# A change to a kernel

A Trainium2 kernel in raw Bass for eight cores. Each change is traced through the code before it is run; then its result is given, and at the end why.

## The inputs

From the reference program:

~~~python
kernel_name = 'mk_xattn_seq_d4_seqx_r4_b9c2e9'
~~~

The reference program's inputs, by name, type and shape, before any split over the cores:

~~~text
x: float32 [8, 256, 256]
ctx_768: float32 [8, 77, 192]
mask_BxS2_if1: int32 [8, 77]
L0_xattn_ln1_g: float32 [256]
L0_xattn_ln1_b: float32 [256]
L0_xattn_ln2_g: float32 [256]
L0_xattn_ln2_b: float32 [256]
L0_xattn_ln3_g: float32 [256]
L0_xattn_ln3_b: float32 [256]
L0_xattn_sa_wq: float32 [256, 1024]
L0_xattn_sa_wk: float32 [256, 1024]
L0_xattn_sa_wv: float32 [256, 1024]
L0_xattn_sa_wo: float32 [1024, 256]
L0_xattn_sa_bo: float32 [256]
L0_xattn_ca_wq: float32 [256, 1024]
L0_xattn_ca_wk: float32 [192, 1024]
L0_xattn_ca_wv: float32 [192, 1024]
L0_xattn_ca_wo: float32 [1024, 256]
L0_xattn_ca_bo: float32 [256]
L0_xattn_ff_w1: float32 [256, 2048]
L0_xattn_ff_b1: float32 [2048]
L0_xattn_ff_w2: float32 [1024, 256]
L0_xattn_ff_b2: float32 [256]
L1_xattn_wq1: float32 [1024, 256]
L1_xattn_wk1: float32 [1024, 256]
L1_xattn_wv1: float32 [1024, 256]
L1_xattn_wo1: float32 [256, 1024]
L1_xattn_bo1: float32 [256]
L1_xattn_wq2: float32 [1024, 256]
L1_xattn_wk2: float32 [1024, 192]
L1_xattn_wv2: float32 [1024, 192]
L1_xattn_wo2: float32 [256, 1024]
L1_xattn_bo2: float32 [256]
L1_xattn_w_geglu: float32 [2048, 256]
L1_xattn_b_geglu: float32 [2048]
L1_xattn_w_ffout: float32 [256, 1024]
L1_xattn_b_ffout: float32 [256]
L1_xattn_ln1_g: float32 [256]
L1_xattn_ln1_b: float32 [256]
L1_xattn_ln2_g: float32 [256]
L1_xattn_ln2_b: float32 [256]
L1_xattn_ln3_g: float32 [256]
L1_xattn_ln3_b: float32 [256]
L2_xattn_Wq: float32 [256, 2048]
L2_xattn_Wk: float32 [192, 2048]
L2_xattn_Wv: float32 [192, 2048]
L2_xattn_Wo: float32 [2048, 256]
L2_xattn_gamma: float32 [256]
L2_xattn_beta: float32 [256]
L3_xattn_ln1_g: float32 [256]
L3_xattn_ln1_b: float32 [256]
L3_xattn_ln2_g: float32 [256]
L3_xattn_ln2_b: float32 [256]
L3_xattn_ln3_g: float32 [256]
L3_xattn_ln3_b: float32 [256]
L3_xattn_Wq1: float32 [256, 1024]
L3_xattn_Wk1: float32 [256, 1024]
L3_xattn_Wv1: float32 [256, 1024]
L3_xattn_Wo1: float32 [1024, 256]
L3_xattn_bo1: float32 [256]
L3_xattn_Wq2: float32 [256, 1024]
L3_xattn_Wk2: float32 [192, 1024]
L3_xattn_Wv2: float32 [192, 1024]
L3_xattn_Wo2: float32 [1024, 256]
L3_xattn_bo2: float32 [256]
L3_xattn_Wff1: float32 [256, 2048]
L3_xattn_bff1: float32 [2048]
L3_xattn_Wff2: float32 [1024, 256]
L3_xattn_bff2: float32 [256]
~~~

## The kernel

This version passes the check below. Parts that the changes do not touch are left out, as marked.

~~~python
import numpy as np
import concourse.bass as bass
from concourse import mybir
F32 = mybir.dt.float32
F32R = mybir.dt.float32r
I32 = mybir.dt.int32
ALU = mybir.AluOpType
ACT = mybir.ActivationFunctionType
AX = mybir.AxisListType
P = 128
NCORES = 8
SEQ, DM = 256, 256
NKEY, DCTX = 77, 192
KEYP = NKEY + 1
HEADS, DH = 16, 64
DATT = HEADS * DH
SCALE = DH ** -0.5
PAIRS = HEADS // 2
DFF = 4 * DM
FFT = DFF // P
MHEADS, MDH = 8, 256
MPAIRS = MHEADS // 2
MSCALE = MDH ** -0.5
JT = SEQ // P
KT = DM // P
CROWS, CT = 96, DCTX // 96
CHUNK = 1024
NSLOT = 12
NSTAGE = 5
NWHOLE = 6
EPS = 1e-5
MASKED = 2.0 ** 127
BLOCKS = 3
PHASES = [("self", 0), ("cross", 0), ("ff", 0), ("self", 1), ("cross", 1), ("ff", 1), ("masked", 0),
          ("self", 2), ("cross", 2), ("ff", 2)]
MASKED_PHASE = 6
EARLY_CONTEXT = MASKED_PHASE + 2
FOLD_AFTER = {1: 0, 2: 1, 4: 2, 5: 3}
FOLD_NAMES = ("MK", "MQ", "MV", "MO")
CHUNKS_OF = {
# ... lines 41 to 45 left out
CONTEXT = ["K0", "V0", "K1", "V1"]
SPLIT_NAMES = [(_g, _n) for _g, (_kind, _) in enumerate(PHASES) for _n in CHUNKS_OF[_kind]]
WHOLE_NAMES = []
# ... lines 49 to 53 left out
WHOLE_AFTER = {7: 6, 20: 1, 22: 2, 23: 1, 25: 1, 26: 3, 31: 4, 39: 3, 40: 1, 44: 3, 48: 3}
STREAM = []
# ... lines 56 to 59 left out
INDEX = {key: i for i, key in enumerate(STREAM)}
NCHUNKS = len(STREAM)
WHOLE = [INDEX[key] for key in WHOLE_NAMES]
SPLIT = [INDEX[key] for key in SPLIT_NAMES]
NTH = {i: n for part in (WHOLE, SPLIT) for n, i in enumerate(part)}
BY_VECTOR = SPLIT[0:3]
BY_POOL = SPLIT[3:]
SPLIT_BY = [18, 22, 27, 36, 40, 45, 48, 54, 54, 54]
def rows_of(i):
    g, name = STREAM[i]
    return CROWS if name[:2] in ("MK", "MV") or (PHASES[g][0] == "cross" and name[0] in "KV") else P
def build(nc, x_in, w_in, ctx_in, mask_in, ln_in, ffb_in, bias_in, mln_in, out):
    def sem(name):
        return nc.alloc_semaphore(name)
    def sb(name, shape, dtype=F32):
        return nc.alloc_sbuf_tensor(name, shape, dtype)
    def ps(name):
        return nc.alloc_psum_tensor(name, [P, 512], F32)
    X = sb("X", [P, JT, DM])
    W = sb("W", [P, NSLOT, 2, CHUNK], F32R)
# ... lines 80 to 98 left out
    V = sb("V", [P, JT, HEADS, DH])
    mv_ = V[0:KEYP, :, :, :].rearrange("p j i d -> p (j i d)")
    Vc = sb("Vc", [NKEY, HEADS, DH])
# ... lines 102 to 105 left out
    oTh, oTl = sb("oTh", [P, 2, SEQ], F32R), sb("oTl", [P, 2, SEQ], F32R)
# ... lines 107 to 114 left out
    bankQ, bankO, bankM, bankA = ps("Q"), ps("O_ps"), ps("M"), ps("A")
# ... lines 116 to 140 left out
    xhat_ready, xT_ready, hT32_ready, hTh_ready, hT_ready = (
        sem("xhat_ready"), sem("xT_ready"), sem("hT32_ready"), sem("hTh_ready"), sem("hT_ready"))
    fold_ready, fold_done = sem("fold_ready"), sem("fold_done")
    S = {}
# ... lines 145 to 152 left out
        S[kind] = {n: sem(f"{kind}_{n}") for n in names.split()}
    went_on = {nc.gpsimd.engine: sem("pool_went_on"), nc.vector.engine: sem("dve_went_on")}
    def after(eng, semaphore, count):
        if count > 0:
            eng.wait_ge(semaphore, count)
    def hold(eng, semaphore, count):
        eng.wait_ge(semaphore, count)
        eng.sem_inc(went_on[eng.engine], 1)
    def norms(g):
        return sum(PHASES[i][0] != "masked" for i in range(g + 1))
# ... lines 163 to 175 left out
    def split_of(i):
        return (vector_split, 2 * BY_VECTOR.index(i) + 2) if i in BY_VECTOR else (pool_split, BY_POOL.index(i) + 1)
    def high(i):
        return W[0:rows_of(i), NTH[i] % NSLOT, 0, :]
    def low(i):
        return W[0:rows_of(i), NTH[i] % NSLOT, 1, :]
    def staged(i):
        return stage[0:rows_of(i), NTH[i] % NSTAGE, :]
    def stage_arrival(i):
        return stage_loaded[NTH[i] % NSTAGE], 16 * (NTH[i] // NSTAGE + 1)
    def whole(i):
        return W32[0:rows_of(i), NTH[i] % NWHOLE, :]
    def arrive(pe, g, name):
        i = INDEX[g, name]
        if i in WHOLE:
            pe.wait_ge(whole_loaded[NTH[i] % NWHOLE], 16 * (NTH[i] // NWHOLE + 1))
        else:
            pe.wait_ge(*split_of(i))
    def w_tile(g, name, lo, n):
        i = INDEX[g, name]
        return high(i)[:, lo:lo + n], low(i)[:, lo:lo + n]
    def whole_tile(g, name, lo, n):
        return whole(INDEX[g, name])[:, lo:lo + n]
    def product(o, lhs, rhs, start, stop, **kw):
        nc.tensor.matmul(o, lhs[0], rhs[0], start=start, stop=False, **kw)
        nc.tensor.matmul(o, lhs[0], rhs[1], start=False, stop=False, **kw)
        return nc.tensor.matmul(o, lhs[1], rhs[0], start=False, stop=stop, **kw)
    def product_early(pe, terms, late, high_there, low_there, starts=(0,), between=lambda: None):
        low_passes = []
        for n, (o, lhs, rhs, _) in enumerate(terms):
            if n < len(high_there):
                pe.wait_ge(*high_there[n])
            nc.tensor.matmul(o, lhs[0], rhs[0], start=(n in starts), stop=False, skip_group_check=True)
            nc.tensor.matmul(o, *((lhs[1], rhs[0]) if late else (lhs[0], rhs[1])), start=False, stop=False,
                             skip_group_check=True)
        between()
        for n, (o, lhs, rhs, last) in enumerate(terms):
            if n < len(low_there):
                pe.wait_ge(*low_there[n])
            low_passes.append(nc.tensor.matmul(o, *((lhs[0], rhs[1]) if late else (lhs[1], rhs[0])), start=False,
                                               stop=last, skip_group_check=True))
        return low_passes
    hT = [(hTh[:, k, :], hTl[:, k, :]) for k in range(KT)]
    def hT_there(g):
        return [[(semaphore, KT * (norms(g) - 1) + k + 1) for k in range(KT)] for semaphore in (hTh_ready, hT_ready)]
    def hT_tokens(j):
        return [(hTh[:, k, j * P:(j + 1) * P], hTl[:, k, j * P:(j + 1) * P]) for k in range(KT)]
    def turnbank(g):
        return bankM, bankT[1]
    def wholebank(g):
        bank = bankQ if PHASES[g][0] == "ff" else bankT[0]
        return bank[:, :].rearrange("p (k t) -> p k t", k=KT)
    def pe_turn_x(pe, g):
        masked = PHASES[g][0] == "masked"
        source = X if masked else xhat
        for j in range(JT):
            if masked:
                pe.wait_ge(x_done, JT * (g - 1) + j + 1)
            else:
                pe.wait_ge(xhat_ready, JT * (norms(g) - 1) + j + 1)
            for k in range(KT):
                t = nc.tensor.transpose(turnbank(g)[k][:, j * P:(j + 1) * P], source[:, j, k * P:(k + 1) * P],
                                        ident[:, :])
                if j == JT - 1:
                    t.then_inc(xT_ready, 1)
    def weigh_pair(pe, s, p, bank, heads, keys, values, there):
        for k, v in enumerate(values):
            for hh in range(2):
                if k == 0 and hh < len(there):
                    pe.wait_ge(*there[hh])
                m = nc.tensor.matmul(bank[hh * DH:(hh + 1) * DH, 0:SEQ], v[:, 2 * p + hh, :],
                                     probT[0:keys, heads[hh][0], heads[hh][1] + k * SEQ:heads[hh][1] + (k + 1) * SEQ],
                                     start=(k == 0), stop=(k == len(values) - 1), skip_group_check=True)
        m.then_inc(s["o_ready"], 1)
    def o_project(pe, s, g, r, p):
        if p % 4 == 0:
            arrive(pe, g, f"O{p // 4}")
        if p == 0:
            after(pe, x_done, JT * g)
        rhs = w_tile(g, f"O{p // 4}", (p % 4) * DM, DM)
        terms = [(accum[:, j, :], [o[:, p % 2, j * P:(j + 1) * P] for o in (oTh, oTl)], rhs, p == PAIRS - 1)
                 for j in range(JT)]
        product_early(pe, terms, 0, [(s["o_high"], PAIRS * r + p + 1)], [(s["o_split"], PAIRS * r + p + 1)],
                      starts=(0,) if p == 0 else ())[-1].then_inc(s["o_step"], 1)
    def pe_self(pe, g):
        s, r = S["self"], PHASES[g][1]
        def qk(p):
            if p % 2 == 0:
                arrive(pe, g, f"QK{p // 2}")
            if p > 0:
                pe.wait_ge(s["qk_copied"], PAIRS * r + p)
            if p == 0:
                after(pe, fold_done, folded_before(g) - 1)
                if g + 1 == EARLY_CONTEXT:
                    pe.wait_ge(S["cross"]["k_copied"], 2 * r + 1)
            terms = [(bankQ[:, half * SEQ:(half + 1) * SEQ],
                      w_tile(g, f"QK{p // 2}", half * 512 + k * 256 + (p % 2) * P, P), hT[k], k == KT - 1)
                     for k in range(KT) for half in range(2)]
            there = [[signal for signal in part for half in range(2)] for part in hT_there(g)] if p == 0 else ((), ())
            product_early(pe, terms, 1, *there)[-1].then_inc(s["qk_ready"], 1)
        def values(n):
            half, j = n // 2, n % 2
            if j == 0:
                arrive(pe, g, f"V{half}")
            if n == 2 and g + 1 == EARLY_CONTEXT:
                pe.wait_ge(S["cross"]["k_copied"], 2 * r + 2)
            if n == 3:
                after(pe, fold_done, folded_before(g))
            for k in range(KT):
                m = product(valuebank[n][:, :], hT_tokens(j)[k], w_tile(g, f"V{half}", k * 512, 512),
                            start=(k == 0), stop=(k == KT - 1))
            m.then_inc(s["v_ready"], 1)
        def scores(p):
            pe.wait_ge(s["qk_copied"], PAIRS * r + p + 1)
            if p == 0:
                after(pe, fold_done, folded_before(g))
                if g + 1 == EARLY_CONTEXT:
                    pe.wait_ge(S["cross"]["v_copied"], 2 * r + 2)
            else:
                pe.wait_ge(s["p_norm"], HEADS * r + 2 * p - 1)
            u = p % 2
            halves_ = [slice(0, DH), slice(DH, 2 * DH)]
            for j in range(JT):
                for hh, i in enumerate(halves_):
                    m = nc.tensor.matmul(headbank[(2 * p + hh) % 3][:, j * SEQ:(j + 1) * SEQ], qkT[i, u, j * P:(j + 1) * P],
                                         qkT[i, u, SEQ:2 * SEQ], start=True, stop=True)
            m.then_inc(s["s_ready"], 1)
        def turn(h):
            pe.wait_ge(s["p_norm"], HEADS * r + h + 1)
            if h < 2:
                pe.wait_ge(s[("v_by_act", "v_by_dve")[h]], 2 * r + 1)
            else:
                pe.wait_ge(s[("pT_by_act", "pT_by_dve")[h % 2]], PAIRS * r + h // 2)
            for k in range(JT):
                for j in range(JT):
                    t = nc.tensor.transpose(bankT[h % 2][:, k * SEQ + j * P:k * SEQ + (j + 1) * P],
                                            prob[:, h % 2, j * SEQ + k * P:j * SEQ + (k + 1) * P],
                                            ident[:, :])
            t.then_inc(s["pT_ready"], 1)
        def weigh(p):
            after(pe, s["o_split"], PAIRS * r + p)
            if p == 0:
                pe.wait_ge(s["v_by_act"], 2 * r + 2)
                pe.wait_ge(s["v_by_dve"], 2 * r + 2)
            there = [(s[n], PAIRS * r + p + 1) for n in ("pT_by_act", "pT_by_dve")]
            weigh_pair(pe, s, p, bankO, [(0, 0), (1, 0)], P, [V[:, j, :, :] for j in range(JT)], there)
# ... lines 322 to 328 left out
        for p in range(PAIRS):
# ... lines 330 to 335 left out
            if p + 2 < PAIRS:
                qk(p + 2)
            elif p + 2 == PAIRS and g + 1 != EARLY_CONTEXT:
                cross_keys(pe, g + 1, 0)
            if p >= 1 and p != PAIRS - 2:
                o_project(pe, s, g, r, p - 1)
            weigh(p)
        o_project(pe, s, g, r, PAIRS - 1)
        if g + 1 != EARLY_CONTEXT:
            cross_values(pe, g + 1, 0)
            cross_keys(pe, g + 1, 1)
        pe_turn_x(pe, g + 1)
    def cross_keys(pe, g, half):
        s, r = S["cross"], PHASES[g][1]
        arrive(pe, g, f"K{half}")
        if r == 0 and half == 0:
            pe.wait_ge(ctx_loaded, 16)
            pe.wait_ge(ctx_padded, 1)
        for i in range(4):
            for c in range(CT):
                m = nc.tensor.matmul(keybank[half][:, i * KEYP:(i + 1) * KEYP],
                                     whole_tile(g, f"K{half}", c * 512 + i * P, P), ctx[:, c, :],
                                     start=(c == 0), stop=(c == CT - 1))
        m.then_inc(s["k_ready"], 1)
    def cross_valuebank(g, half):
        return bankS[1] if half == 0 else bankS[0] if g == EARLY_CONTEXT else bankA
    def cross_values(pe, g, half):
        s, r = S["cross"], PHASES[g][1]
        arrive(pe, g, f"V{half}")
        for c in range(CT):
            m = nc.tensor.matmul(cross_valuebank(g, half)[0:NKEY, :], ctx[:, c, 0:NKEY],
                                 whole_tile(g, f"V{half}", c * 512, 512), start=(c == 0), stop=(c == CT - 1))
        m.then_inc(s["v_ready"], 1)
    def pe_cross(pe, g):
        s, r = S["cross"], PHASES[g][1]
        def query(p):
            if p % 4 == 0:
                arrive(pe, g, f"Q{p // 4}")
            after(pe, s["q_copied"], PAIRS * r + p - 1)
            terms = [(query_bank(p), w_tile(g, f"Q{p // 4}", k * 512 + (p % 4) * P, P), hT[k], k == KT - 1)
                     for k in range(KT)]
            low = product_early(pe, terms, 1, *(hT_there(g) if p == 0 else ((), ())))
            low[-1].then_inc(s["q_ready"], 1)
        def scores(p):
            if p in (0, PAIRS // 2):
                pe.wait_ge(s["k_copied"], 2 * r + 1 + p // (PAIRS // 2))
            if p >= 2:
                pe.wait_ge(s["p_norm"], PAIRS * r + p - 1)
            if p == 1:
                pe.wait_ge(s["v_copied"], 2 * r + 1)
            u = p % 2
            pe.wait_ge(s["q_copied"], PAIRS * r + p + 1)
            for j in range(JT):
                m = nc.tensor.matmul(bankS[u][:, j * 2 * KEYP:(j + 1) * 2 * KEYP], qkT[:, u, j * P:(j + 1) * P],
                                     kT[:, p, :, :].rearrange("p e c -> p (e c)"), start=True, stop=True)
            m.then_inc(s["s_ready"], 1)
        def turn(p):
            pe.wait_ge(s["p_norm"], PAIRS * r + p + 1)
            if p >= 2:
                pe.wait_ge(s["pT_copied"], PAIRS * r + p - 1)
            turn_quad(p % 2, bankT[p % 2]).then_inc(s["pT_ready"], 1)
        def weigh(p):
            after(pe, s["o_split"], PAIRS * r + p)
            if p == 0:
                pe.wait_ge(s["v_copied"], 2 * r + 2)
                pe.wait_ge(s["k_copied"], 2 * r + 2)
            weigh_pair(pe, s, p, bankO, [(p % 2, 0), (p % 2, SEQ)], NKEY, [Vc[:, :, :]], [(s["pT_copied"], PAIRS * r + p + 1)])
        query(0)
        query(1)
        scores(0)
        query(2)
        scores(1)
        if g != EARLY_CONTEXT:
            pe.wait_ge(x_done, JT * g)
            cross_values(pe, g, 1)
        for p in range(PAIRS):
            turn(p)
            if p + 3 < PAIRS:
                query(p + 3)
            if p == PAIRS - 4:
                scores(PAIRS - 2)
            if 2 <= p != PAIRS - 2:
                o_project(pe, s, g, r, p - 2)
            if p >= 1:
                weigh(p - 1)
            if p == PAIRS - 2:
                o_project(pe, s, g, r, p - 2)
            if p + 2 < PAIRS - 2:
                scores(p + 2)
            elif p == PAIRS - 4:
                scores(PAIRS - 1)
            if p == PAIRS - 3 and g in FOLD_AFTER:
                fold_unit(pe, g, 0)
        weigh(PAIRS - 1)
        o_project(pe, s, g, r, PAIRS - 2)
        o_project(pe, s, g, r, PAIRS - 1)
        pe_fold(pe, g)
    def query_bank(p):
        return qkbank[p % 2][:, 0:SEQ]
    def turn_quad(u, bank):
        for j in range(JT):
            for hh in range(2):
                i, o = 2 * j + hh, quad_of(j, hh)
                t = nc.tensor.transpose(bank[0:NKEY, o * P:(o + 1) * P], prob[:, u, i * NKEY:(i + 1) * NKEY], ident[:, :])
        return t
    def folded_before(g):
        return MPAIRS * sum(i < g for i in FOLD_AFTER)
    def fold_bank(g, u):
        return foldbank["last" if g + 1 == MASKED_PHASE else PHASES[g][0]][u]
    def fold_unit(pe, g, u):
        stage_ = FOLD_AFTER[g]
        name = f"{FOLD_NAMES[stage_]}{u}"
        arrive(pe, g, name)
        bank = fold_bank(g, u)
        if bank is bankA:
            pe.wait_ge(x_done, JT * (g + 1))
        if stage_ > 0 and stage_ != 2:
            pe.wait_ge(fold_done, MPAIRS * (stage_ - 1) + u + 1)
        if stage_ in (0, 2):
            for i in range(4):
                for c in range(CT):
                    m = nc.tensor.matmul(bank[:, i * KEYP:(i + 1) * KEYP], whole_tile(g, name, c * 512 + i * P, P),
                                         ctx[:, c, :], start=(c == 0), stop=(c == CT - 1))
        elif stage_ == 1:
            for k in range(KT):
                for hh in range(2):
                    i = 2 * k + hh
                    for d in range(2):
                        m = nc.tensor.matmul(bank[:, i * KEYP:(i + 1) * KEYP],
                                             whole_tile(g, name, (2 * hh + d) * DM + k * P, P),
                                             foldT[:, 4 * u + 2 * hh + d, :], start=(d == 0), stop=(d == 1))
        else:
            for hh in range(2):
                for d in range(2):
                    m = nc.tensor.matmul(bank[0:KEYP, hh * DM:(hh + 1) * DM], foldT[:, 4 * u + 2 * hh + d, :],
                                         whole_tile(g, name, (2 * hh + d) * DM, DM), start=(d == 0), stop=(d == 1))
        m.then_inc(fold_ready, 1)
    def pe_fold(pe, g):
        if g in FOLD_AFTER:
            for u in range(1, MPAIRS):
                fold_unit(pe, g, u)
        if g + 1 < len(PHASES):
            pe_turn_x(pe, g + 1)
    def pe_ff(pe, g):
        s, r = S["ff"], PHASES[g][1]
        def up(i):
            if i % 2 == 0:
                arrive(pe, g, f"GA{i // 2}")
            after(pe, s["f_split"], FFT * r + i - 2)
            if i < 2:
                after(pe, fold_done, folded_before(g) - 1 + i)
            terms = [(bank[i % 3][:, 0:SEQ], w_tile(g, f"GA{i // 2}", half * 512 + k * 256 + (i % 2) * P, P), hT[k],
                      k == KT - 1) for half, bank in enumerate((gatebank, upbank)) for k in range(KT)]
            if i == 0:
                low = product_early(pe, terms, 1, *hT_there(g), starts=(0, KT))
# ... lines 491 to 494 left out
        def down(i):
            if i % 4 == 0:
                arrive(pe, g, f"D{i // 4}")
            if i == 0:
                after(pe, x_done, JT * g)
            rhs = w_tile(g, f"D{i // 4}", (i % 4) * DM, DM)
            terms = [(accum[:, j, :], [f[:, i % 2, j * P:(j + 1) * P] for f in (qkh, qkl)], rhs, i == FFT - 1)
                     for j in range(JT)]
            product_early(pe, terms, 0, [(s["f_high"], FFT * r + i + 1)], [(s["f_split"], FFT * r + i + 1)],
                          starts=(0,) if i == 0 else ())[-1].then_inc(s["f_step"], 1)
        up(0)
        up(1)
# ... lines 507 to 514 left out
    def pe_masked(pe, g):
        s = S["masked"]
        def scores(u):
            if u == 0:
                pe.wait_ge(fold_done, MPAIRS * 2)
                pe.wait_ge(mask_ready, 3)
            if u >= 2:
                pe.wait_ge(fold_done, MPAIRS * 3 + 2)
            for j in range(JT):
                o = scorebank[u][:, j * 2 * KEYP:(j + 1) * 2 * KEYP]
                for k in range(KT):
                    if u == 0 and j == 0:
                        pe.wait_ge((xT_by_act, xT_by_dve)[k], 1)
                    nc.tensor.matmul(o, xT[:, k, j * P:(j + 1) * P],
                                     mkT[:, 4 * u + 2 * k:4 * u + 2 * k + 2, :].rearrange("p i c -> p (i c)"),
                                     start=(j == 0 and k == 0), stop=False, skip_group_check=True)
                m = nc.tensor.matmul(o, ones[:, :], maskrow[:, :, :].rearrange("p e c -> p (e c)"), start=False, stop=True,
                                     skip_group_check=True)
            m.then_inc(s["s_ready"], 1)
        def turn(u):
            pe.wait_ge(s["p_norm"], u + 1)
            if u == 1:
                pe.wait_ge(xT_by_dve, 1)
            after(pe, s["pT_copied"], u - 1)
            turn_quad(u % 2, maskedbank[u % 2]).then_inc(s["pT_ready"], 1)
        def weigh(u):
            if u == 0:
                pe.wait_ge(fold_done, MPAIRS * 4)
            pe.wait_ge(s["pT_copied"], u + 1)
            for j in range(JT):
                for hh in range(2):
                    i = quad_of(j, hh)
                    m = nc.tensor.matmul(accum[:, j, :], probT[0:NKEY, u % 2, i * P:(i + 1) * P],
                                         mv_[0:NKEY, (2 * u + hh) * MDH:(2 * u + hh + 1) * MDH],
                                         start=(u == 0 and j == 0 and hh == 0), stop=(u == MPAIRS - 1 and hh == 1),
                                         skip_group_check=True)
            m.then_inc(s["o_step"], 1)
        scores(0)
        scores(1)
# ... lines 554 to 565 left out
        pe_turn_x(pe, g + 1)
    def copy(o, i):
        return nc.scalar.activation(o, i, ACT.Copy)
    def act_split(act, i, halves_=range(2)):
        for half in halves_:
            if half == 0:
                act.wait_ge(*stage_arrival(i))
            part = slice(half * CHUNK // 2, (half + 1) * CHUNK // 2)
            copy(high(i)[:, part], staged(i)[:, part]).then_inc(vector_high, 1)
    def act_hT_high(act, g):
        for k in range(KT):
            act.wait_ge(xT_ready, KT * g + k + 1)
            source = turnbank(g)[k][:, 0:SEQ]
            if k > 0:
                act.wait_ge(hT32_ready, KT * (norms(g) - 1) + 1)
            gain, offset = gain_of(g, k)
            i = nc.scalar.activation(hTh[:, k, :], source, ACT.Identity, scale=gain, bias=offset)
            i.then_inc(hTh_ready, 1)
    def act_x_copy(act, g):
        act.wait_ge(xT_ready, KT * g + 1)
        copy(xT[:, 0, :], turnbank(g)[0][:, 0:SEQ]).then_inc(xT_by_act, 1)
    def act_o_high(act, s, r, p, bank=bankO):
        act.wait_ge(s["o_ready"], PAIRS * r + p + 1)
        after(act, s["o_step"], PAIRS * r + p - 1)
        copy(oTh[:, p % 2, :], bank[:, 0:SEQ]).then_inc(s["o_high"], 1)
    def act_bias(act, g):
        n = norms(g) + 1
        if PHASES[g][0] != "masked" and n < norms(len(PHASES) - 1):
            after(act, xb_done, n - 1)
            act.dma_start(bias[:, n % 2, :], bias_in[n:n + 1, :].partition_broadcast(P)).then_inc(bias_loaded[n % 2], 16)
    def act_k_copy(act, r, half):
        s = S["cross"]
        if half == 0:
            act.wait_ge(keys_zeroed, 1)
        act.wait_ge(s["k_ready"], 2 * r + half + 1)
        for e in range(2):
            i = copy(*key_columns(half, e))
        i.then_inc(s["k_copied"], 1)
    def act_cross_v(act, g, half):
        s, r = S["cross"], PHASES[g][1]
        act.wait_ge(s["v_ready"], 2 * r + half + 1)
        copy(Vc[:, 8 * half:8 * half + 8, :], bank_pairs(cross_valuebank(g, half), NKEY)).then_inc(s["v_copied"], 1)
    def act_self(act, g):
        s, r = S["self"], PHASES[g][1]
        c = S["cross"]
        def qk_copy(p):
            act.wait_ge(s["qk_ready"], PAIRS * r + p + 1)
            after(act, s["s_ready"], PAIRS * r + p - 1)
            nc.scalar.activation(qkT[:, p % 2, 0:SEQ], bankQ[:, 0:SEQ], ACT.Copy, scale=SCALE)
            copy(qkT[:, p % 2, SEQ:512], bankQ[:, SEQ:512]).then_inc(s["qk_copied"], 1)
        def v_copy(n):
            half, j = n // 2, n % 2
            act.wait_ge(s["v_ready"], 4 * r + n + 1)
            copy(value_columns(P, j, half), bank_pairs(valuebank[n], P)).then_inc(s["v_by_act"], 1)
        def exps(h):
            act.wait_ge(s["max_ready"], HEADS * r + h + 1)
            u, hh = h // 2 % 2, h % 2
            bank = headbank[h % 3]
            for j in range(JT):
                e = nc.scalar.activation(bank[:, j * SEQ:(j + 1) * SEQ],
                                         bank[:, j * SEQ:(j + 1) * SEQ], ACT.Exp,
                                         bias=negmax[:, hh, j:j + 1], accum_out=sums[:, u, 2 * hh + j:2 * hh + j + 1])
            e.then_inc(s["exp_done"], 1)
        def pT_copy(h):
            act.wait_ge(s["pT_ready"], HEADS * r + h + 1)
            after(act, s["o_ready"], PAIRS * r + h // 2)
            copy(probT[:, h % 2, :], bankT[h % 2][:, :]).then_inc(s["pT_by_act"], 1)
        qk_copy(0)
        if g == 0:
            act_split(act, BY_VECTOR[2])
        v_copy(0)
        exps(0)
        qk_copy(1)
        exps(1)
        v_copy(2)
        for p in range(PAIRS):
            pT_copy(2 * p)
            if p + 1 < PAIRS:
                exps(2 * p + 2)
            if p + 2 < PAIRS:
                qk_copy(p + 2)
            if p + 1 < PAIRS:
                exps(2 * p + 3)
            if p + 2 == PAIRS and g + 1 != EARLY_CONTEXT:
                act_k_copy(act, r, 0)
            act_o_high(act, s, r, p)
        if g + 1 != EARLY_CONTEXT:
            act_cross_v(act, g + 1, 0)
        act_hT_high(act, g + 1)
        if g + 1 != EARLY_CONTEXT:
            act_k_copy(act, r, 1)
        act_bias(act, g)
    def value_columns(keys, j, half):
        return V[0:keys, j, 8 * half:8 * half + 8, :]
    def bank_pairs(bank, keys):
        return bank[0:keys, :].rearrange("p (i d) -> p i d", i=8)
    def key_columns(half, e):
        rows_ = slice(e * DH, (e + 1) * DH)
        return (kT[rows_, half * 4:(half + 1) * 4, e, :],
                keybank[half][rows_, 0:4 * KEYP].rearrange("p (i c) -> p i c", i=4))
    def act_cross(act, g):
        s, r = S["cross"], PHASES[g][1]
        def q_copy(p):
            act.wait_ge(s["q_ready"], PAIRS * r + p + 1)
            after(act, s["s_ready"], PAIRS * r + p - 1)
            nc.scalar.activation(qkT[:, p % 2, 0:SEQ], query_bank(p), ACT.Copy, scale=SCALE)\
                .then_inc(s["q_copied"], 1)
        def exps(p):
            act.wait_ge(s["max_ready"], PAIRS * r + p + 1)
            for j in range(JT):
                e = exp_tiles(p % 2, bankS[p % 2], j)
            e.then_inc(s["exp_done"], 1)
        q_copy(0)
        q_copy(1)
        exps(0)
        q_copy(2)
        exps(1)
        for p in range(PAIRS):
            if p == PAIRS - 3:
                exps(p + 1)
            if p == 0:
                if g != EARLY_CONTEXT:
                    act_cross_v(act, g, 1)
            elif p < PAIRS - 3:
                exps(p + 1)
            if p + 3 < PAIRS:
                q_copy(p + 3)
            if p >= 1:
                act_o_high(act, s, r, p - 1)
            if p == PAIRS - 3:
                exps(p + 2)
        act_fold(act, g, lambda: act_o_high(act, s, r, PAIRS - 1), ACT.Gelu)
        act_bias(act, g)
    def exp_tiles(u, bank, j):
        for hh in range(2):
            i = 2 * j + hh
            scores = bank[:, i * KEYP:i * KEYP + NKEY]
            e = nc.scalar.activation(scores, scores, ACT.Exp, bias=negmax[:, u, i:i + 1], accum_out=sums[:, u, i:i + 1])
        return e
    def quad_of(j, hh):
        return 2 * hh + j
    def act_fold(act, g, before_last=lambda: None, table=None):
        def load_table():
            if table is not None:
                nc.scalar.activation(warm[:, 1:2], warm[:, 0:1], table)
        def fold_copy(u):
            stage_ = FOLD_AFTER[g]
            act.wait_ge(fold_ready, MPAIRS * stage_ + u + 1)
            source = fold_bank(g, u)
            if stage_ == 3:
                i = copy(mv_[:, 512 * u:512 * (u + 1)], source[0:KEYP, :])
            else:
                i = nc.scalar.activation((mkT if stage_ == 1 else foldT)[:, 4 * u:4 * u + 4, :],
                                         source[:, 0:4 * KEYP].rearrange("p (i c) -> p i c", i=4), ACT.Copy,
                                         scale=MSCALE if stage_ == 1 else 1.0)
            i.then_inc(fold_done, 1)
        folds = g in FOLD_AFTER
        if folds:
            fold_copy(0)
        before_last()
        load_table()
        if folds:
            fold_copy(1)
            fold_copy(2)
        if g + 1 == MASKED_PHASE:
            act_x_copy(act, g + 1)
        elif g + 1 < len(PHASES):
            act_hT_high(act, g + 1)
        if folds:
            fold_copy(3)
    def act_ff(act, g):
        s, r = S["ff"], PHASES[g][1]
        if r == 0:
            act.wait_ge(consts_loaded, 32)
        def gelu(i):
            act.wait_ge(s["g_ready"], FFT * r + i + 1)
            after(act, s["f_ready"], FFT * r + i - 1)
            nc.scalar.activation(prob[:, i % 2, 0:SEQ], gatebank[i % 3][:, 0:SEQ], ACT.Gelu,
                                 bias=ffb[:, r, FFT + i:FFT + i + 1]).then_inc(s["gelu_done"], 1)
        def f_high(i):
            act.wait_ge(s["f_ready"], FFT * r + i + 1)
            after(act, s["f_step"], FFT * r + i - 1)
            copy(qkh[:, i % 2, 0:SEQ], upbank[i % 3][:, 0:SEQ]).then_inc(s["f_high"], 1)
        for i in range(FFT):
            gelu(i)
            f_high(i)
        act_fold(act, g, table=ACT.Exp if g + 1 < len(PHASES) else None)
        act_bias(act, g)
    def act_masked(act, g):
        s = S["masked"]
        def exps(u):
            act.wait_ge(s["max_ready"], u + 1)
            for j in range(JT):
                e = exp_tiles(u % 2, scorebank[u], j)
            e.then_inc(s["exp_done"], 1)
        for u in range(MPAIRS):
            exps(u)
        act_k_copy(act, BLOCKS - 1, 0)
        act_cross_v(act, EARLY_CONTEXT, 0)
        act_cross_v(act, EARLY_CONTEXT, 1)
        act_k_copy(act, BLOCKS - 1, 1)
        act_hT_high(act, g + 1)
    def minus(o, a, high_):
        return nc.vector.tensor_tensor(o, a, high_.bitcast(F32), ALU.subtract)
    def dve_split(dve, i, halves_=range(2)):
        for half in halves_:
            dve.wait_ge(vector_high, 2 * BY_VECTOR.index(i) + half + 1)
            part = slice(half * CHUNK // 2, (half + 1) * CHUNK // 2)
            minus(low(i)[:, part], staged(i)[:, part], high(i)[:, part]).then_inc(vector_split, 1)
    def dve_stats(dve, n, written):
        for j in range(JT):
            hold(dve, *written(j))
            nc.vector.bn_stats(bnst[:, j, :], X[:, j, :]).then_inc(bn_ready, 1)
        for j in range(JT):
            hold(dve, bn_ready, JT * n + j + 1)
            nc.vector.bn_aggr(mv[:, j, :], bnst[:, j, :]).then_inc(ln_stats, 1)
        dve.wait_ge(ln_stats, JT * (n + 1))
        nc.vector.tensor_scalar(veps[:, :], mv[:, :, 1], EPS, None, ALU.add).then_inc(ln_eps, 1)
    def dve_xhat(dve, g):
        dve.wait_ge(rstd_ready, g + 1)
        for j in range(JT):
            nc.vector.tensor_scalar(xhat[:, j, :], X[:, j, :], mv[:, j, 0:1], rstd[:, j:j + 1],
                                    ALU.subtract, ALU.mult).then_inc(xhat_ready, 1)
    def gain_of(g, k):
        kind, blk = PHASES[g]
        row = blk * 3 + ("self", "cross", "ff").index(kind)
        return lnT[:, 0, row, k:k + 1], lnT[:, 1, row, k:k + 1]
    def gain_of(g, k):
        kind, blk = PHASES[g]
        row = blk * 3 + ("self", "cross", "ff").index(kind)
        return lnT[:, 0, row, k:k + 1], lnT[:, 1, row, k:k + 1]
    def dve_hT_low(dve, g):
# ... lines 798 to 806 left out
        for k in range(KT):
            dve.wait_ge(hTh_ready, KT * (norms(g) - 1) + k + 1)
            minus(hTl[:, k, :], hT32[:, k, :], hTh[:, k, :]).then_inc(hT_ready, 1)
    def dve_norm_into(dve, g):
        if PHASES[g][0] == "masked":
            dve.wait_ge(xT_ready, KT * (g + 1))
            nc.vector.tensor_copy(xT[:, 1, :], turnbank(g)[1][:, 0:SEQ]).then_inc(xT_by_dve, 1)
        else:
            dve_stats(dve, g, lambda j: (x_done, JT * (g - 1) + j + 1))
            dve_xhat(dve, g)
            dve_hT_low(dve, g)
    def dve_mask(dve):
        dve.wait_ge(consts_loaded, 32)
        for e in range(2):
            i = nc.vector.tensor_scalar(mask32[:, e, 0:NKEY], maskint[:, :], 0.0, 1.0, ALU.not_equal, ALU.subtract)
        i.then_inc(mask_ready, 1)
        dve.wait_ge(mask_ready, 1)
        nc.vector.tensor_scalar(maskrow[:, :, :], mask32[:, :, :], MASKED, None, ALU.mult).then_inc(mask_ready, 1)
        nc.vector.tensor_copy(ones[:, :], ones32[:, :]).then_inc(mask_ready, 1)
    def dve_o_low(dve, s, r, p, bank=bankO):
        dve.wait_ge(s["o_high"], PAIRS * r + p + 1)
        minus(oTl[:, p % 2, :], bank[:, 0:SEQ], oTh[:, p % 2, :]).then_inc(s["o_split"], 1)
    def dve_residual(dve, g, step, count):
        dve.wait_ge(step, count)
        dve.wait_ge(xb_done, norms(g))
        for j in range(JT):
            nc.vector.tensor_tensor(X[:, j, :], accum[:, j, :], X[:, j, :], ALU.add).then_inc(x_done, 1)
    def dve_self(dve, g):
        s, r = S["self"], PHASES[g][1]
        c = S["cross"]
        def maxima(h):
            dve.wait_ge(s["s_ready"], PAIRS * r + h // 2 + 1)
            nc.vector.tensor_reduce(negmax[:, h % 2, 0:JT], headbank[h % 3][:, :].rearrange("p (j k) -> p j k", j=JT),
                                    AX.X, ALU.max, negate=True).then_inc(s["max_ready"], 1)
        def v_copy(n):
            half, j = n // 2, n % 2
            dve.wait_ge(s["v_ready"], 4 * r + n + 1)
            nc.vector.tensor_copy(value_columns(P, j, half), bank_pairs(valuebank[n], P)).then_inc(s["v_by_dve"], 1)
        def normalise(h):
            u, at = h // 2 % 2, slice(2 * (h % 2), 2 * (h % 2) + 2)
            dve.wait_ge(s["exp_done"], HEADS * r + h + 1)
            nc.vector.reciprocal(rsum[:, u, at], sums[:, u, at]).then_inc(s["sum_inv"], 1)
            dve.wait_ge(s["sum_inv"], HEADS * r + h + 1)
            after(dve, s["pT_ready"], HEADS * r + h - 1)
            nc.vector.tensor_tensor(prob[:, h % 2, :].rearrange("p (j k) -> p j k", j=JT),
                                    headbank[h % 3][:, :].rearrange("p (j k) -> p j k", j=JT),
                                    rsum[:, u, at].unsqueeze(2).broadcast_to([P, JT, SEQ]), ALU.mult)\
                .then_inc(s["p_norm"], 1)
        def pT_copy(h):
            dve.wait_ge(s["pT_ready"], HEADS * r + h + 1)
            after(dve, s["o_ready"], PAIRS * r + h // 2)
            nc.vector.tensor_copy(probT[:, h % 2, :], bankT[h % 2][:, :]).then_inc(s["pT_by_dve"], 1)
        if g == 0:
            dve_split(dve, BY_VECTOR[2])
        v_copy(1)
        maxima(0)
        maxima(1)
        normalise(0)
        v_copy(3)
        for p in range(PAIRS):
            normalise(2 * p + 1)
            if p > 0:
                dve_o_low(dve, s, r, p - 1)
            if p + 1 < PAIRS:
                maxima(2 * p + 2)
                maxima(2 * p + 3)
            pT_copy(2 * p + 1)
            if p + 1 < PAIRS:
                normalise(2 * p + 2)
        dve_o_low(dve, s, r, PAIRS - 1)
        dve_residual(dve, g, s["o_step"], PAIRS * (r + 1))
        dve_stats(dve, g + 1, lambda j: (x_done, JT * g + j + 1))
        dve_xhat(dve, g + 1)
        dve_hT_low(dve, g + 1)
        if g == 0:
            dve_mask(dve)
    def quad(u):
        return prob[:, u, 0:4 * NKEY].rearrange("p (i k) -> p i k", i=4)
    def bank_quad(bank):
        return bank[:, 0:4 * KEYP].rearrange("p (i k) -> p i k", i=4)[:, :, 0:NKEY]
    def dve_cross(dve, g):
        s, r = S["cross"], PHASES[g][1]
        def maxima(p):
            dve.wait_ge(s["s_ready"], PAIRS * r + p + 1)
            nc.vector.tensor_reduce(negmax[:, p % 2, :], bank_quad(bankS[p % 2]), AX.X, ALU.max, negate=True)\
                .then_inc(s["max_ready"], 1)
        def pT_copy(p):
            after(dve, s["o_ready"], PAIRS * r + p - 1)
            pT_copy_quad(dve, s, PAIRS * r, p, bankT[p % 2])
        def normalise(p):
            after(dve, s["pT_ready"], PAIRS * r + p - 1)
            normalise_quad(dve, s, PAIRS * r, p, bankS[p % 2])
        maxima(0)
        maxima(1)
        normalise(0)
        normalise(1)
        for p in range(PAIRS):
            if 1 < p < PAIRS - 3:
                maxima(p + 1)
            if p == PAIRS - 3:
                maxima(p + 2)
                normalise(p + 1)
            pT_copy(p)
            if p == 0:
                maxima(2)
            elif p < PAIRS - 3:
                normalise(p + 1)
            if p == PAIRS - 4:
                maxima(p + 2)
            if p >= 1:
                dve_o_low(dve, s, r, p - 1)
            if p == PAIRS - 3:
                normalise(p + 2)
        dve_o_low(dve, s, r, PAIRS - 1)
        dve_residual(dve, g, s["o_step"], PAIRS * (r + 1))
        dve_norm_into(dve, g + 1)
    def normalise_quad(dve, s, done, p, bank):
        dve.wait_ge(s["exp_done"], done + p + 1)
        nc.vector.reciprocal(rsum[:, p % 2, :], sums[:, p % 2, :]).then_inc(s["sum_inv"], 1)
        dve.wait_ge(s["sum_inv"], done + p + 1)
        nc.vector.tensor_tensor(quad(p % 2), bank_quad(bank), rsum[:, p % 2, :].unsqueeze(2).broadcast_to([P, 4, NKEY]),
                                ALU.mult).then_inc(s["p_norm"], 1)
    def pT_copy_quad(dve, s, done, p, bank):
        dve.wait_ge(s["pT_ready"], done + p + 1)
        nc.vector.tensor_copy(probT[0:NKEY, p % 2, :], bank[0:NKEY, :]).then_inc(s["pT_copied"], 1)
    def dve_ff(dve, g):
        s, r = S["ff"], PHASES[g][1]
        def gate(i):
            dve.wait_ge(s["a_ready"], FFT * r + i + 1)
            dve.wait_ge(s["gelu_done"], FFT * r + i + 1)
            a = upbank[i % 3][:, 0:SEQ]
            nc.vector.scalar_tensor_tensor(a, a, ffb[:, r, i:i + 1], prob[:, i % 2, 0:SEQ], ALU.add, ALU.mult)\
                .then_inc(s["f_ready"], 1)
        def f_low(i):
            dve.wait_ge(s["f_high"], FFT * r + i + 1)
            minus(qkl[:, i % 2, 0:SEQ], upbank[i % 3][:, 0:SEQ], qkh[:, i % 2, 0:SEQ]).then_inc(s["f_split"], 1)
        for i in range(FFT):
            gate(i)
            f_low(i)
        dve_residual(dve, g, s["f_step"], FFT * (r + 1))
        if g + 1 < len(PHASES):
            dve_norm_into(dve, g + 1)
    def dve_masked(dve, g):
        s = S["masked"]
        def maxima(u):
            dve.wait_ge(s["s_ready"], u + 1)
            if u >= 2:
                dve.wait_ge(s["exp_done"], u - 1)
            nc.vector.tensor_reduce(negmax[:, u % 2, :], bank_quad(scorebank[u]), AX.X, ALU.max, negate=True)\
                .then_inc(s["max_ready"], 1)
        def normalise(u):
            after(dve, s["pT_ready"], u - 1)
            normalise_quad(dve, s, 0, u, scorebank[u])
        def pT_copy(u):
            after(dve, s["o_step"], u - 1)
            pT_copy_quad(dve, s, 0, u, maskedbank[u % 2])
        maxima(0)
        maxima(1)
        normalise(0)
        maxima(2)
        normalise(1)
        for u in range(MPAIRS):
            pT_copy(u)
            if u == 0:
                maxima(3)
            if u + 2 < MPAIRS:
                normalise(u + 2)
        dve.wait_ge(s["o_step"], MPAIRS)
        for j in range(JT):
            nc.vector.tensor_tensor(X[:, j, :], accum[:, j, :], X[:, j, :], ALU.add).then_inc(s["r_ready"], 1)
        dve_stats(dve, g, lambda j: (s["r_ready"], j + 1))
        dve.wait_ge(mln_loaded, 32)
        for j in range(JT):
# ... lines 980 to 990 left out
    def pool_rsqrt(pool, g):
        hold(pool, ln_eps, g + 1)
        nc.gpsimd.tensor_tensor(rstd[:, :], veps[:, :], halves[:, :], ALU.pow).then_inc(rstd_ready, 1)
    def pool_bias(pool, g):
        n = norms(g) - 1
        hold(pool, xhat_ready, JT * (n + 1))
        hold(pool, bias_loaded[n % 2], 16 * (n // 2 + 1))
        nc.gpsimd.tensor_tensor(X[:, :, :], X[:, :, :], bias[:, n % 2:n % 2 + 1, :].broadcast_to([P, JT, DM]), ALU.add)\
            .then_inc(xb_done, 1)
    def pool_stream(pool, chunks, between):
        def high_load(i):
            n = BY_POOL.index(i)
            pool.wait_ge(*stage_arrival(i))
            if NTH[i] >= NSLOT:
                pool.wait_ge(*released(SPLIT[NTH[i] - NSLOT]))
            pool.dma_start(high(i), staged(i)).then_inc(high_loaded[n % NSTAGE], 16)
# ... lines 1007 to 1016 left out
    def pool_between(pool, g):
        kind = PHASES[g][0]
        if kind != "masked":
            pool_bias(pool, g)
    PE = {"self": pe_self, "cross": pe_cross, "ff": pe_ff, "masked": pe_masked}
    ACTE = {"self": act_self, "cross": act_cross, "ff": act_ff, "masked": act_masked}
    DVE = {"self": dve_self, "cross": dve_cross, "ff": dve_ff, "masked": dve_masked}
    x_tiles = x_in.rearrange("(t p) d -> p t d", p=P)
    out_tiles = out.rearrange("(t p) d -> p t d", p=P)
    with nc.Block() as block:
# ... lines 1027 to 1051 left out
        def _(pool):
# ... lines 1053 to 1055 left out
            nc.gpsimd.memset(mask32[:, :, :], 0.0).then_inc(consts_made, 1)
            nc.gpsimd.memset(ctx[:, :, NKEY:KEYP], 0.0).then_inc(ctx_padded, 1)
            nc.gpsimd.memset(kT[:, :, :, :], 0.0).then_inc(keys_zeroed, 1)
            pool.wait_ge(consts_made, 2)
# ... lines 1060 to 1070 left out
        def _(act):
            act.dma_start(X[:, 1, :], x_tiles[:, 1, :]).then_inc(x_loaded[1], 16)
            act.dma_start(lnT[:, :, :, :], ln_in).then_inc(ln_loaded, 16)
            act.dma_start(ctx[:, :, 0:NKEY], ctx_in).then_inc(ctx_loaded, 16)
            act.wait_ge(warm_made, 1)
            nc.scalar.activation(warm[:, 1:2], warm[:, 0:1], ACT.Exp)
            act_split(act, BY_VECTOR[0])
            act.wait_ge(ln_loaded, 16)
            act_hT_high(act, 0)
            act_split(act, BY_VECTOR[1])
            for g, (kind, _) in enumerate(PHASES):
                ACTE[kind](act, g)
        @block.vector
        def _(dve):
            nc.vector.memset(warm[:, :], 0.0).then_inc(warm_made, 1)
            dve_stats(dve, 0, lambda j: (x_loaded[j], 16))
            dve_xhat(dve, 0)
            dve_split(dve, BY_VECTOR[0])
            dve.wait_ge(ln_loaded, 16)
            dve_hT_low(dve, 0)
            dve_split(dve, BY_VECTOR[1])
            for g, (kind, _) in enumerate(PHASES):
                DVE[kind](dve, g)
        @block.tensor
        def _(pe):
            pe.wait_ge(consts_made, 3)
            pe_turn_x(pe, 0)
            for g, (kind, _) in enumerate(PHASES):
                PE[kind](pe, g)
def side_by_side(parts):
    c = np.concatenate(parts, axis=1)
    return np.concatenate([c, c[:P - len(c)]]) if len(c) < P else c
def chunks_of_phase(kind, w):
    def cols(m, rows, lo, n):
        return [m[k:k + rows, lo:lo + n] for k in range(0, len(m), rows)]
    def tall(m, n):
        return side_by_side([m[P * (4 * n + i):P * (4 * n + i + 1)] for i in range(4)])
# ... lines 1108 to 1132 left out
def kernel(**inputs):
# ... lines 1134 to 1165 left out
    args = [nc.dram_tensor(n, per_core[0][n].shape, mybir.dt.from_np(per_core[0][n].dtype), kind="ExternalInput").ap()
            for n in order]
    out = nc.dram_tensor("out", (SEQ, DM), F32, kind="ExternalOutput").ap()
# ... lines 1169 to 1172 left out
~~~

## The check

Each version is built for the chip and then run in the instruction-level simulator with its race detector on. The run must end, and the outputs must be finite and agree with the reference within bounds. A version can fail by a data race, a semaphore race, a deadlock, NaN or inf, wrong values, a read of memory that it has not written, or a refusal by the build. The simulator fills memory that was never written with NaN and refuses most reads of bytes that still belong to an earlier tile.

## Change 1, to the kernel above

~~~diff
--- before.py
+++ after.py
@@ -238,12 +238,12 @@
                                         ident[:, :])
                 if j == JT - 1:
                     t.then_inc(xT_ready, 1)
-    def weigh_pair(pe, s, p, bank, heads, keys, values, there):
+    def weigh_pair(pe, s, p, bank, heads, keys, values, there, at=0):
         for k, v in enumerate(values):
             for hh in range(2):
                 if k == 0 and hh < len(there):
                     pe.wait_ge(*there[hh])
-                m = nc.tensor.matmul(bank[hh * DH:(hh + 1) * DH, 0:SEQ], v[:, 2 * p + hh, :],
+                m = nc.tensor.matmul(bank[hh * DH:(hh + 1) * DH, at:at + SEQ], v[:, 2 * p + hh, :],
                                      probT[0:keys, heads[hh][0], heads[hh][1] + k * SEQ:heads[hh][1] + (k + 1) * SEQ],
                                      start=(k == 0), stop=(k == len(values) - 1), skip_group_check=True)
         m.then_inc(s["o_ready"], 1)
@@ -395,11 +395,12 @@
                 pe.wait_ge(s["pT_copied"], PAIRS * r + p - 1)
             turn_quad(p % 2, bankT[p % 2]).then_inc(s["pT_ready"], 1)
         def weigh(p):
-            after(pe, s["o_split"], PAIRS * r + p)
+            after(pe, s["o_split"], PAIRS * r + p - p % 2)
             if p == 0:
                 pe.wait_ge(s["v_copied"], 2 * r + 2)
                 pe.wait_ge(s["k_copied"], 2 * r + 2)
-            weigh_pair(pe, s, p, bankO, [(p % 2, 0), (p % 2, SEQ)], NKEY, [Vc[:, :, :]], [(s["pT_copied"], PAIRS * r + p + 1)])
+            weigh_pair(pe, s, p, bankM if p == PAIRS - 1 else bankO, [(p % 2, 0), (p % 2, SEQ)], NKEY, [Vc[:, :, :]],
+                       [(s["pT_copied"], PAIRS * r + p + 1)], 0 if p == PAIRS - 1 else p % 2 * SEQ)
         query(0)
         query(1)
         scores(0)
@@ -408,25 +409,26 @@
         if g != EARLY_CONTEXT:
             pe.wait_ge(x_done, JT * g)
             cross_values(pe, g, 1)
-        for p in range(PAIRS):
-            turn(p)
-            if p + 3 < PAIRS:
-                query(p + 3)
-            if p == PAIRS - 4:
-                scores(PAIRS - 2)
-            if 2 <= p != PAIRS - 2:
-                o_project(pe, s, g, r, p - 2)
-            if p >= 1:
-                weigh(p - 1)
-            if p == PAIRS - 2:
-                o_project(pe, s, g, r, p - 2)
-            if p + 2 < PAIRS - 2:
-                scores(p + 2)
-            elif p == PAIRS - 4:
-                scores(PAIRS - 1)
-            if p == PAIRS - 3 and g in FOLD_AFTER:
-                fold_unit(pe, g, 0)
-        weigh(PAIRS - 1)
+        query(3)
+        for a in range(0, PAIRS, 2):
+            for p in (a, a + 1):
+                if p + 2 < PAIRS:
+                    scores(p + 2)
+                turn(p)
+            for p in (a, a + 1):
+                if p + 4 < PAIRS:
+                    query(p + 4)
+            last = a + 2 == PAIRS
+            for p in (a, a + 1):
+                if p >= 2:
+                    o_project(pe, s, g, r, p - 2)
+                if last:
+                    weigh(p)
+            for p in (a, a + 1):
+                if not last:
+                    weigh(p)
+        if g in FOLD_AFTER:
+            fold_unit(pe, g, 0)
         o_project(pe, s, g, r, PAIRS - 2)
         o_project(pe, s, g, r, PAIRS - 1)
         pe_fold(pe, g)
@@ -675,26 +677,31 @@
             for j in range(JT):
                 e = exp_tiles(p % 2, bankS[p % 2], j)
             e.then_inc(s["exp_done"], 1)
+        def group_high(a):
+            act.wait_ge(s["o_ready"], PAIRS * r + a + 2)
+            after(act, s["o_step"], PAIRS * r + a)
+            copy(oTh[:, :, :].rearrange("p u t -> p (u t)"), bankO[:, :]).then_inc(s["o_high"], 2)
         q_copy(0)
         q_copy(1)
         exps(0)
         q_copy(2)
         exps(1)
-        for p in range(PAIRS):
-            if p == PAIRS - 3:
-                exps(p + 1)
-            if p == 0:
-                if g != EARLY_CONTEXT:
-                    act_cross_v(act, g, 1)
-            elif p < PAIRS - 3:
-                exps(p + 1)
-            if p + 3 < PAIRS:
-                q_copy(p + 3)
-            if p >= 1:
-                act_o_high(act, s, r, p - 1)
-            if p == PAIRS - 3:
-                exps(p + 2)
-        act_fold(act, g, lambda: act_o_high(act, s, r, PAIRS - 1), ACT.Gelu)
+        if g != EARLY_CONTEXT:
+            act_cross_v(act, g, 1)
+        q_copy(3)
+        for a in range(0, PAIRS, 2):
+            for p in (a, a + 1):
+                if p + 2 < PAIRS:
+                    exps(p + 2)
+            for p in (a, a + 1):
+                if p + 4 < PAIRS:
+                    q_copy(p + 4)
+            if a + 2 < PAIRS:
+                group_high(a)
+        def last_high():
+            act_o_high(act, s, r, PAIRS - 2)
+            act_o_high(act, s, r, PAIRS - 1, bankM)
+        act_fold(act, g, ahead_of_all=last_high, table=ACT.Gelu)
         act_bias(act, g)
     def exp_tiles(u, bank, j):
         for hh in range(2):
@@ -704,7 +711,7 @@
         return e
     def quad_of(j, hh):
         return 2 * hh + j
-    def act_fold(act, g, before_last=lambda: None, table=None):
+    def act_fold(act, g, ahead_of_all=lambda: None, table=None):
         def load_table():
             if table is not None:
                 nc.scalar.activation(warm[:, 1:2], warm[:, 0:1], table)
@@ -720,9 +727,9 @@
                                          scale=MSCALE if stage_ == 1 else 1.0)
             i.then_inc(fold_done, 1)
         folds = g in FOLD_AFTER
+        ahead_of_all()
         if folds:
             fold_copy(0)
-        before_last()
         load_table()
         if folds:
             fold_copy(1)
@@ -896,28 +903,27 @@
         def normalise(p):
             after(dve, s["pT_ready"], PAIRS * r + p - 1)
             normalise_quad(dve, s, PAIRS * r, p, bankS[p % 2])
+        def group_low(a):
+            dve.wait_ge(s["o_high"], PAIRS * r + a + 2)
+            minus(oTl[:, :, :].rearrange("p u t -> p (u t)"), bankO[:, :], oTh[:, :, :].rearrange("p u t -> p (u t)"))                .then_inc(s["o_split"], 2)
         maxima(0)
         maxima(1)
         normalise(0)
         normalise(1)
-        for p in range(PAIRS):
-            if 1 < p < PAIRS - 3:
-                maxima(p + 1)
-            if p == PAIRS - 3:
-                maxima(p + 2)
-                normalise(p + 1)
-            pT_copy(p)
-            if p == 0:
-                maxima(2)
-            elif p < PAIRS - 3:
-                normalise(p + 1)
-            if p == PAIRS - 4:
-                maxima(p + 2)
-            if p >= 1:
-                dve_o_low(dve, s, r, p - 1)
-            if p == PAIRS - 3:
-                normalise(p + 2)
-        dve_o_low(dve, s, r, PAIRS - 1)
+        for a in range(0, PAIRS, 2):
+            if a + 2 < PAIRS:
+                maxima(a + 2)
+            if a > 0:
+                group_low(a - 2)
+            pT_copy(a)
+            if a + 3 < PAIRS:
+                maxima(a + 3)
+            pT_copy(a + 1)
+            for p in (a + 2, a + 3):
+                if p < PAIRS:
+                    normalise(p)
+        dve_o_low(dve, s, r, PAIRS - 2)
+        dve_o_low(dve, s, r, PAIRS - 1, bankM)
         dve_residual(dve, g, s["o_step"], PAIRS * (r + 1))
         dve_norm_into(dve, g + 1)
     def normalise_quad(dve, s, done, p, bank):
~~~

### Trace

1. Hunks in order.
- `weigh_pair` gains `at=0`, a column offset of the output bank.
- `pe_cross.weigh`: the `o_split` wait is rounded down to even; pairs go to `bankO` columns 0 or 256, pair 7 to `bankM` column 0.
- `pe_cross` loop: done in twos; `query(3)` is earlier; `fold_unit(pe, g, 0)` moves from trip 5 to after `weigh(7)`.
- `act_cross`: `group_high` copies 512 columns of `bankO` to `oTh`, `o_high` +2; `last_high` handles pairs 6 and 7.
- `act_fold`: `before_last` (after `fold_copy(0)`) becomes `ahead_of_all` (before it).
- `dve_cross`: `group_low` on 512 columns, `o_split` +2; pairs 6 and 7 singly.

2. Do the queues meet in order (r=0)?
- PE: q0 q1 s0 q2 s1 (values) q3 | s2 t0 s3 t1 q4 q5 w0 w1 | s4 t2 s5 t3 q6 q7 o0 o1 w2 w3 | s6 t4 s7 t5 o2 o3 w4 w5 | t6 t7 o4 w6 o5 w7 | fold0 o6 o7.
- ACT: q0 q1 e0 q2 e1 (v) q3 | e2 e3 q4 q5 H0 | e4 e5 q6 q7 H2 | e6 e7 H4 | o_high 6, 7.
- DVE: m0 m1 n0 n1 | m2 c0 m3 c1 n2 n3 | m4 L0 c2 m5 c3 n4 n5 | m6 L2 c4 m7 c5 n6 n7 | L4 c6 c7 | low 6, 7.

First trip: `scores(2)` needs `p_norm` 1 and `q_copied` 3, both ahead of anything that waits on it. `scores(3)` needs `q_copied` 4; `query(3)` is already issued. `weigh(1)` needs `o_split` 0 and `pT_copied` 2. H0 then meets `o_ready` 2.
Middle: L0 waits for `o_high` 2; H0 follows e3 and q5, which need only scores 2 and 3 and query 5. o0 waits for `o_split` 1 and sees 2. `weigh(2)` and `weigh(3)` wait for 2. `pT_copy(4)` needs `o_ready` 3, from w2, which needs L0 and c2, both earlier on DVE.
Last: o4 needs `o_split` 5; L4 gives 6. `weigh(6)` and `weigh(7)` need 6. c6 needs `o_ready` 5, c7 needs 6, both from w4 and w5. No cycle appears.

3. Are the shared operands free when overwritten? H2 rewrites both `oTh` slots and waits for `o_step` 2, the last matmul of o1. L2 follows H2 through `o_high` 4. Pair 6 waits for `o_step` 5 and pair 7 for 6. `negmax`, `sums` and `bankS` still close through `scores(p)` waiting for `p_norm` p-1. `q_copy(4)` waits for `s_ready` 3, so `qkT` slot 0 is read out. `normalise(3)` waits for `pT_ready` 2. The `bankA` values are copied before o0, since `weigh(0)` waits for `v_copied` 2r+2.

4. Does `weigh(1)` with `start=True` harm pair 0 in the same bank? The clear acts on `has_written` bits, not data, per the Trainium skill's PSUM page, and pair 0's group has finished. H0 starts only after w1, and w2 only after L0, so no engine reads `bankO` while PE writes it. Operands are 512 contiguous fp32 columns, one bank. VectorE takes only one PSUM input. Legal.

5. Is an increment of 2 on one compute instruction accepted? The passing code uses 1 on every printed compute instruction, and the skill overview speaks of compute semaphores by 1. Whether 2 is refused is not stated outright; a residual doubt, not a finding.

6. Is `bankM` free at `weigh(7)`? If it serves queries, `weigh(7)` follows `pT_copied` 8, hence `scores(7)`, hence `q_copied` 8. The later `pe_turn_x` writes `bankM` after `xhat_ready`, which follows the residual, `o_step` 8 and `o_split` 8. That pair of accesses is ordered.

7. What about `fold_unit(pe, g, 0)`, directly after `weigh(7)`? The table `foldbank` is left out, but the old position limits it. Formerly it ran in trip 5, after `scores(7)` was issued, with scores 6 and 7 still in `bankS`, the turns using both `bankT`, the weights in `bankO` and the sum in `bankA` (`bank is bankA` would wait for this phase's `x_done`, impossible there). Of the eight apparent banks, the finished query banks remain: `bankQ` or `bankM`.

8. Case `bankM`: `fold_unit` at g=1, stage 0, waits only for its chunk in `arrive`. It would write `bankM` right after `weigh(7)`, while ACT's `act_o_high(..., bankM)` and DVE's `dve_o_low(..., bankM)` still have to read pair 7. Nothing orders them: a data race.

9. Case `bankQ`: who writes it next? `wholebank(g)` gives `bankQ` when the phase is "ff", and g+1 is ff at g=1 and g=4. No printed line uses `wholebank`; `dve_hT_low` is partly left out and ends by reading `hT32`, so that view is most likely DVE's full-precision copy.
Before: `fold_copy(0)`, then `before_last()` with `act_o_high(7)`. So `fold_copy(0)` preceded `o_high` 8, thus o7, `o_step` 8, residual, `xhat_ready`, `xT_ready` and the DVE write.
Now: `ahead_of_all()` then `fold_copy(0)`. `o_high` 8 can fire while `fold_copy(0)` is still to come. Then DVE does low 7, PE does o7, DVE the residual, statistics and xhat, PE turns, and DVE starts on `hT32`.

10. Does another line restore that order? `pe_fold` units 1 to 3 wait for `fold_done` of the preceding stage only; at stage 0 for none. `pe_turn_x` waits for `xhat_ready`. `up(0)` waits for `fold_done`, but on PE, too late for DVE. ACT's k=1 copy waits for `hT32_ready`, and this indicates that DVE's first `hT32` write does not wait for ACT's whole sequence. A wait on `hTh_ready` for k=0 before that first write would close the gap, because ACT issues `fold_copy(0)` before `act_hT_high`; the lines that would hold it are left out.

11. Remaining: only cross phases 1 and 4 fold; at phase 8, `folds` is false. `act_ff` keeps its order, as it never passed a callback. Release counts in `released` are left out.

12. Weighing: the loop, counts and double-width copies close. The moved fold loses the ordering that `fold_copy(0)` before `act_o_high(7)` provided, and either likely fold bank leads to two unordered PSUM accesses. The bank table and the first `hT32` wait are unseen, so certainty is limited. The forecast is a data race in the first cross phase, on the bank of fold unit 0.

Verdict before the run: it fails with a data race (chance of passing: 38 in 100).

### Result

The version failed with a data race.

~~~text
PsumBankConflict: PSUM bank conflict (core 0): DVE WRITE(Q) and the earlier Activation READ(Q) both use PSUM bank 4, partitions 0-31, and nothing orders them: the earlier instruction is Activation instruction #133 and engine DVE is only synchronized with Activation instructions through #132.
Prior Instruction I-845 : ACT Activation wait:S[fold_ready]>=1 out=[dt.float32@foldT_set:[[1248, 128], [1, 312]]] in=[dt.float32@Q_set:[[512, 128], [1, 312]], 0, 1, 0] func=ActivationFunctionType.Copy  update:S[fold_done]++1
Current Instruction I-1876 : DVE TensorScalarPtr wait:S[xT_ready]>=6 out=[dt.float32@Q_set+256:[[512, 128], [1, 256]]] in=[dt.float32@T1_set:[[512, 128], [1, 256]], dt.float32@lnT_set+5:[[36, 128], [1, 1]], dt.float32@lnT_set+23:[[36, 128], [1, 1]]] op0=AluOpType.mult reverse0=False op1=AluOpType.add reverse1=False apply_transpose=False is_tensor_scalar_addr=False is_scalar_tensor_tensor=False is_tensor_tensor_scan=False negate_second_output=False  update:S[hT32_ready]++1
~~~

## Trying a fix

Step 9 names this fault, in bank Q: DVE I-1876 (`xT_ready` 6, phase 2, k=1) is ordered only through Activation #132, and I-845, #133, is `fold_copy(0)`, now behind `last_high`. DVE must wait for its `fold_done`; waiting there keeps the new Activation order.

~~~diff
--- before.py
+++ after.py
@@ -926,4 +926,6 @@
         dve_o_low(dve, s, r, PAIRS - 1, bankM)
         dve_residual(dve, g, s["o_step"], PAIRS * (r + 1))
+        if g in FOLD_AFTER:
+            dve.wait_ge(fold_done, folded_before(g) + 1)
         dve_norm_into(dve, g + 1)
     def normalise_quad(dve, s, done, p, bank):
~~~

The wait asks for `fold_done` 1 in phase 1 and 9 in phase 4, exactly the increment of `fold_copy(0)`. That copy needs `last_high` and `fold_unit(pe, g, 0)`, neither of which waits for DVE work behind the new wait, so no cycle arises. Units 1 to 3 keep their places after pair 7's copy. The remaining risk is a fault hidden in later phases or in the left-out release counts; a pass is more likely. Chance of passing: 83 in 100.

The patched version passed the check.

The run confirms that waiting for the increment of `fold_copy(0)` orders DVE's write in both folding cross phases; the patched version was not run on a chip. The patch cures the fault and keeps change 1 whole. It orders more than it must: the statistics and `xhat` are held too, though of these steps only `dve_hT_low` writes the bank. A wait between `dve_xhat` and `dve_hT_low` in `dve_norm_into` would be narrower; no run tested that.

## Why change 1 failed

The rule is from the Trainium skill's PSUM page: two engines on one bank and quadrant need a semaphore between them, and the chip does not arbitrate. Before the change, ACT's queue held `fold_copy(0)` ahead of the last `o_high`, so the chain to DVE's write covered it. A chip could collide, or read overwritten fold data, but DVE's long chain may leave ACT finished first; not run.

The trace in hindsight. The forecast was right, and step 9 decided it: the bank, the phase and the lost `o_high` 8 chain are what the message shows. The bank choice in step 7 was elimination, since `foldbank` is left out; step 8's `bankM` case does not occur for unit 0 here.

Step 2 is false in "need only scores 2 and 3 and query 5": `exps(3)` also waits for `max_ready` 4, from `maxima(3)`, issued after `pT_copy(0)`. No cycle follows. Step 10 is false in "`fold_done` of the preceding stage only; at stage 0 for none": stage 2 waits for none either, and a unit in `bankA` waits for `x_done`.

Step 5's doubt over +2 is settled for the check: the patched version keeps it and passes. Step 10's unseen DVE wait is settled: in the failing version nothing orders the pair.

To carry over. When a callback or copy is reordered on one engine's queue, list every access, to PSUM or SBUF, that used to come before a signal on that queue and now comes after it. Then check which later conflicting access on another engine was ordered only through that signal; in PSUM, any access by another engine to the same bank and quadrant conflicts.
